# A change to a kernel

A Trainium2 kernel in raw Bass. Each change is traced through the code before it is run; then its result is given, and at the end why.

## The inputs

The reference program's inputs, by name, type and shape:

~~~text
x: float32 [6250, 256]
src: int32 [106250]
dst: int32 [106250]
edge_type_8: int32 [106250]
edge_weight1: float32 [106250, 1]
L0_gnn_weight: float32 [4, 256, 256]
L0_gnn_w_comp: float32 [8, 4]
L0_gnn_loop_weight: float32 [256, 256]
L0_gnn_h_bias: float32 [256]
L0_ffn_gate_w: float32 [256, 16]
L0_ffn_gate_b: float32 [16]
L0_ffn_w1: float32 [16, 256, 512]
L0_ffn_b1: float32 [16, 512]
L0_ffn_w2: float32 [16, 512, 256]
L0_ffn_b2: float32 [16, 256]
L0_ffn_gamma: float32 [256]
L0_ffn_beta: float32 [256]
~~~

## The kernel

This version passes the check below. Parts that the changes do not touch are left out, as marked.

~~~python
from contextlib import ExitStack
import concourse.bass as bass
from concourse import mybir
F32 = mybir.dt.float32
I32 = mybir.dt.int32
U32 = mybir.dt.uint32
ALU = mybir.AluOpType
ACT = mybir.ActivationFunctionType
AX = mybir.AxisListType
N_NODES = 6250
N_EDGES = 106250
D = 256
RELS = 8
BASES = 4
EXPERTS = 16
FF = 512
EPS = 1e-5
P = 128
TILE = 125
TILES = N_NODES // TILE
assert TILE * TILES == N_NODES
EDGE_COLS = 832
EDGES_PAD = P * EDGE_COLS
LAST_COLS = N_EDGES - (P - 1) * EDGE_COLS
BLOCK = 32
BLOCKS = EDGE_COLS // BLOCK
CHUNKS = 2
ROUND = CHUNKS * P
# ... lines 29 to 34 stand in the diff
MAX_ROUNDS = EDGES_PAD // ROUND + MIN_ROUNDS
WAVES = 2
WAVE_TILES = [23, 27]
WAVE_START = [0, 23]
assert sum(WAVE_TILES) == TILES
CAP = (-(-max(WAVE_TILES) * TILE // P) + 1) * P
REGIONS = EXPERTS * CAP
# ... lines 42 to 44 left out
MOE = [RING * (TILES - MIX_FROM),
       -(-((2 * WAVE_TILES[1] * TILE + EXPERTS * (P - 1)) // P) // RING) * RING]
assert MOE[0] >= (2 * WAVE_TILES[0] * TILE + EXPERTS * (P - 1)) // P
MOE_ALL = sum(MOE)
# ... lines 49 to 56 stand in the diff
def build(nc, x, src, dst, etype, eweight, basis, comp, loop_w, h_bias, gate_w, gate_b, w_cat,
          gamma, beta, out):
    ctx = ExitStack()
    with ctx:
        def sb(name, shape, dt=F32):
            return ctx.enter_context(nc.sbuf_tensor(name, shape, dt))
        def sem(name):
            return ctx.enter_context(nc.semaphore(name))
# ... lines 65 to 69 left out
        pair_d = dram("pair_d", (N_NODES, 2 * D))
        disp_d = [dram(f"disp{w}_d", (REGIONS + P + 1, D)) for w in range(WAVES)]
        moe_d = [dram(f"moe{w}_d", (MOE[w] * P, D)) for w in range(WAVES)]
        ident = sb("ident", [P, P])
        ones = sb("ones", [P, P])
        row0 = sb("row0", [P, P])
        before = sb("before", [P, P])
        zeros = sb("zeros", [P, D])
# ... lines 78 to 85 left out
        gam = sb("gam", [P, D])
        bet = sb("bet", [P, D])
        src_i = sb("src_i", [P, EDGE_COLS], I32)
        dst_i = sb("dst_i", [P, EDGE_COLS], I32)
        et_i = sb("et_i", [P, EDGE_COLS], I32)
        nrm = sb("nrm", [P, EDGE_COLS])
        meta = sb("meta", [P, EDGE_COLS, 3], I32)
        tail_meta = sb("tail_meta", [P, (META_ROWS - EDGES_PAD) // P, 3], I32)
        meta_f = meta[:, :, :].bitcast(F32)
        bmin = sb("bmin", [P, BLOCKS])
        bmax = sb("bmax", [P, BLOCKS])
        bid = sb("bid", [P, BLOCKS])
        bidr = sb("bidr", [P, BLOCKS])
        tlo = sb("tlo", [P, TILES])
        candA = sb("candA", [P, TILES, BLOCKS])
        candB = sb("candB", [P, TILES, BLOCKS])
        ends = sb("ends", [P, 2 * TILES])
        ends1 = sb("ends1", [2 * TILES, 1])
# ... lines 104 to 110 left out
        comp_s = sb("comp_s", [P, RELS * BASES])
        bas = sb("bas", [P, BASES, 2, D])
        w_rel = sb("w_rel", [P, 2, RELS, D])
        xin = [sb(f"xin{i}", [TILE, D]) for i in range(2)]
# ... lines 115 to 120 left out
        hr = [sb(f"hr{i}", [TILE, RELS * D]) for i in range(2)]
# ... lines 122 to 154 left out
        padr_i = [sb(f"padr_i{w}", [TILE, EXPERTS], I32) for w in range(WAVES)]
# ... lines 156 to 166 left out
        xd = [sb(f"xd{i}", [P, D]) for i in range(RING)]
        xdT = [sb(f"xdT{i}", [P, 2, P]) for i in range(RING)]
        w_s = [sb(f"w_s{i}", [P, W_COLS]) for i in range(RING)]
        hT = [sb(f"hT{i}", [P, 4, P]) for i in range(RING)]
# ... lines 171 to 187 stand in the diff
        h_p = bank[5:8]
        const_loaded = sem("const_loaded")
        edges_loaded = sem("edges_loaded")
        basis_loaded = sem("basis_loaded")
        pool_const = sem("pool_const")
        pads_set = sem("pads_set")
        zeros_set = sem("zeros_set")
        meta_built = sem("meta_built")
        nrm_copied = sem("nrm_copied")
        meta_stored = sem("meta_stored")
        zero_rows = sem("zero_rows")
        ends_ready = sem("ends_ready")
        ends_turned = sem("ends_turned")
        ends_max = sem("ends_max")
        ends_back = sem("ends_back")
        ranges_ready = sem("ranges_ready")
        w_ready = sem("w_ready")
        x_loaded = [sem(f"x_loaded{i}") for i in range(2)]
        var_ready = sem("var_ready")
        std_ready = sem("std_ready")
        xn_ready = sem("xn_ready")
# ... lines 209 to 217 left out
        gathered = [[sem(f"gathered{q}_{c}") for c in range(CHUNKS)] for q in range(PHASES)]
# ... lines 219 to 235 left out
        rank_done = sem("rank_done")
# ... lines 237 to 242 stand in the diff
        w_loaded = [sem(f"w_loaded{i}") for i in range(RING)]
# ... lines 244 to 250 left out
        moe_stored = [sem(f"moe_stored{w}") for w in range(WAVES)]
# ... lines 252 to 265 stand in the diff
            u1 = eng.snap((r >> (PHASES.bit_length() - 1)) + 1, min_val=1, max_val=TILES * MAX_ROUNDS)
            q = eng.snap(r & (PHASES - 1), min_val=0, max_val=PHASES - 1)
# ... lines 268 to 290 left out
        def all_tiles(eng, one, peel=False):
# ... lines 292 to 303 left out
            with eng.Fori(MIX_FROM + 1 + peel, TILES) as t:
# ... lines 305 to 316 stand in the diff
                             ).then_inc(edges_loaded, 16)
                sp.dma_start(dst_t[P - 1:P, 0:LAST_COLS],
                             src_t[(P - 1) * EDGE_COLS:N_EDGES].rearrange("(p c) -> p c", p=1)
                             ).then_inc(edges_loaded, 16)
# ... lines 321 to 325 left out
            sp.dma_start(gam[:, :], gamma.rearrange("(a o) -> a o", a=1).to_broadcast([P, D])).then_inc(const_loaded, 16)
            sp.dma_start(bet[:, :], beta.rearrange("(a o) -> a o", a=1).to_broadcast([P, D])).then_inc(const_loaded, 16)
            def load_x(t, i):
                sp.dma_start(xin[i][:, :], x[bass.ds(t * TILE, TILE), :]).then_inc(x_loaded[i], 16)
            def store_h(t, i):
                sp.wait_ge(xnT_ready, t + 1)
                sp.dma_start(xnT_d[bass.ds(t * P, P), :], xnT[i][:, :, :].rearrange("p k n -> p (k n)")
                             ).then_inc(xnT_stored[i], 16)
                sp.wait_ge(h_out_act, 2 * t + 2)
                sp.wait_ge(h_out_dve, 2 * t + 2)
                sp.dma_start(h_d[bass.ds(t * TILE * RELS, TILE * RELS), :].rearrange("(n r) o -> n (r o)", r=RELS),
                             hr[i][:, :]).then_inc(h_stored[i], 16)
            def store_edges():
                sp.wait_ge(meta_built, 1)
                sp.wait_ge(nrm_copied, 1)
                sp.dma_start(meta_d[0:EDGES_PAD, :].rearrange("(p c) f -> p (c f)", p=P),
                             meta[:, :, :].rearrange("p c f -> p (c f)")).then_inc(meta_stored, 16)
                sp.dma_start(meta_d[EDGES_PAD:META_ROWS, :].rearrange("(p c) f -> p (c f)", p=P),
                             tail_meta[:, :, :].rearrange("p c f -> p (c f)")).then_inc(meta_stored, 16)
# ... lines 345 to 361 stand in the diff
            sp.wait_ge(meta_stored, 32)
# ... lines 363 to 368 left out
            def load_meta(q, u1):
                e0 = sp.snap(edge, min_val=0, max_val=META_ROWS - ROUND)
                sp.wait_ge(phase_free[q], u1)
                sp.dma_start(m_s[q][:, :], meta_d[bass.ds(e0, ROUND), :].rearrange("(p c) f -> p (c f)", p=P)
                             ).then_inc(meta_loaded[q], 16)
                sp.reg_add(edge, edge, ROUND)
# ... lines 375 to 403 stand in the diff
            nc.gpsimd.memset(row0[:, :], 0.0)
# ... lines 405 to 426 left out
            pool.drain().then_inc(pool_const, 1)
# ... lines 428 to 439 left out
            def scatter(t, w):
# ... lines 441 to 443 left out
                for k in range(2):
                    nc.gpsimd.indirect_dma_start(
                        out=disp_d[w], out_offset=bass.IndirectOffsetOnAxis(ap=slots[:, k:k + 1], axis=0),
# ... lines 447 to 453 stand in the diff
            scatter(TILES - 2, 1)
            scatter(TILES - 1, 1)
            def gather_y(t, i, w):
                pool.wait_ge(sl_ready, t + 1)
# ... lines 458 to 479 stand in the diff
                nc.scalar.activation(sd[i][:, :], mv[i][:, 1:2], ACT.Sqrt, bias=eps[0:TILE, :]).then_inc(std_ready, 1)
            def act_h(t, i, warm):
                act.wait_ge(xnT_done, t + 1)
                if warm:
                    act.wait_ge(xnT_stored[i], (t // 2) * 16)
                nc.scalar.copy(xnT[i][:, :, :].rearrange("p k n -> p (k n)"), bank[4 + i][:, 0:2 * TILE]
                               ).then_inc(xnT_ready, 1)
            def act_out(t, i, warm):
                if warm:
                    act.wait_ge(h_stored[i], (t // 2) * 16)
                for j in (0, 2):
# ... lines 491 to 513 stand in the diff
                act.dma_start(xd[k][:, :], disp_d[w][bass.ds(row, P), :]).then_inc(xd_loaded[k], 16)
            def load_weights(i, k):
                word = act.value_load(moe_t[0:1, bass.ds(i, 1)], min_val=0, max_val=REGIONS * 32 + 31)
                expert = act.snap((word >> 1) & (EXPERTS - 1), min_val=0, max_val=EXPERTS - 1)
                act.dma_start(w_s[k][:, :], w_cat[bass.ds(expert * P, P), :], cond=(word & 1) == 1
                              ).then_inc(w_loaded[k], 16)
            def act_turn(i, k):
                act.wait_ge(xdT_done, i + 1)
                nc.scalar.copy(xdT[k][:, :, :].rearrange("p k n -> p (k n)"), xdT_p[:, 0:2 * P]).then_inc(xdT_ready, 1)
            def act_relu(i, k):
                act.wait_ge(mm1_done, i + 1)
                for f in range(4):
                    last = nc.scalar.activation(hT[k][:, f, :], h_p[k][:, f * P:(f + 1) * P], ACT.Relu,
                                                bias=w_s[k][:, W_B1 + f:W_B1 + f + 1])
                last.then_inc(hT_ready, 1)
            def store_rows(i, k, w, j):
                act.wait_ge(yo_ready, i + 1)
                act.dma_start(moe_d[w][bass.ds(j * P, P), :], yo[k][:, :]).then_inc(yo_stored[k], 16)
            def finish_std(t):
                act.wait_ge(var2_ready, t + 1)
                nc.scalar.activation(sd_c[:, :], mv_c[:, 1:2], ACT.Sqrt, bias=eps[0:TILE, :]).then_inc(std2_ready, 1)
            def finish_send(t, warm):
                act.wait_ge(xn2_ready, t + 1)
                if warm:
                    for k in range(2):
                        act.wait_ge(sent[k], t * 16)
                nc.scalar.copy(send[:, :], pair[:, 1, :]).then_inc(send_ready, 1)
# ... lines 541 to 543 left out
            def finish_turn(t):
                act.wait_ge(x2T_done, t + 1)
                nc.scalar.copy(xn2T[:, :, :].rearrange("p k n -> p (k n)"), x2T_p[:, 0:2 * TILE]).then_inc(x2T_ready, 1)
            def act_tile(t, w1, w2, m, warm, last=False):
# ... lines 548 to 560 left out
                if not last:
                    act.wait_ge(agg_open, t + 1)
                    act.dma_start(xT_c[:, :], xnT_d[bass.ds(t * P + P, P), :]).then_inc(xTc_loaded, 16)
# ... lines 564 to 568 left out
                act.dma_start(x_c[:, :], x[bass.ds(t * TILE, TILE), :]).then_inc(xc_loaded, 16)
# ... lines 570 to 587 left out
            act.wait_ge(moe_table, 1)
            for k in range(2):
                act.wait_ge(sent[k], 16 * w1)
            with act.Fori(w1 + 2, MIX_FROM) as t:
                act_tile(t, 1, 1, None, True)
                for j in range(EXPERTS // GAP_TILES):
                    e = (t - (w1 + 2)) * (EXPERTS // GAP_TILES) + j
                    r = act.value_load(padr_i[0][0:1, bass.ds(e, 1)], min_val=0, max_val=REGIONS - P)
                    act.dma_start(disp_d[0][bass.ds(r, P), :], zeros[:, :]).then_inc(gaps_zeroed, 16)
            act.wait_ge(gaps_zeroed, 16 * EXPERTS)
# ... lines 598 to 601 left out
            with act.Fori(MIX_FROM + 1, TILES - 1) as t:
                act_tile(t, 1, 1, t - MIX_FROM, True)
            act_tile(TILES - 1, 1, 1, ITERS_A - 1, True, last=True)
# ... lines 605 to 619 stand in the diff
            load_weights(MOE[0], 0)
            def e_std(t, i):
# ... lines 622 to 631 stand in the diff
                    seam = isinstance(m, int) and m == 0
                    act_turn(s, k)
                    if ahead:
# ... lines 635 to 640 left out
                    if ahead or k < RING - 1:
# ... lines 642 to 649 stand in the diff
            act.nop(nofuse=True).then_inc(moe_stored[0], 1)
            with act.Fori(1, ITERS_B - 1) as m:
# ... lines 652 to 655 left out
            store_rows(MOE_ALL - 1, RING - 1, 1, MOE[1] - 1)
# ... lines 657 to 670 stand in the diff
            v.memset(src_i[96:P, :], 0).then_inc(pads_set, 1)
            v.memset(dst_i[96:P, :], NO_NODE).then_inc(pads_set, 1)
            v.memset(et_i[96:P, :], 0).then_inc(pads_set, 1)
            v.memset(nrm[96:P, :], 0.0).then_inc(pads_set, 1)
# ... lines 675 to 681 left out
                v.memset(seen[w][:, :], 0.0)
# ... lines 683 to 703 stand in the diff
                dve.drain()
                v.bn_aggr(mv[i][:, :], st[i][:, :]).then_inc(var_ready, 1)
            def dve_xn(t, i):
                dve.wait_ge(std_ready, t + 1)
                v.reciprocal(rs[i][:, :], sd[i][:, :])
                dve.drain()
                v.tensor_scalar(xn[i][:, :], xin[i][:, :], mv[i][:, 0:1], rs[i][:, :], ALU.subtract, ALU.mult
                                ).then_inc(xn_ready, 1)
            def dve_out(t, i, warm):
                if warm:
                    dve.wait_ge(h_stored[i], (t // 2) * 16)
# ... lines 715 to 744 stand in the diff
                v.tensor_scalar(has[:, :], er[:, 0:TILES], 0.5, None, ALU.is_ge)
                v.tensor_scalar(fst[:, :], er[:, 0:TILES], -1.0, BIG, ALU.mult, ALU.add)
                dve.drain()
                v.tensor_tensor(fst[:, :], fst[:, :], has[:, :], ALU.mult)
                dve.drain()
                v.tensor_scalar(start_t[:, :], fst[:, :], float(BLOCK), None, ALU.mult)
                v.tensor_tensor(rnf[:, :], er[:, TILES:2 * TILES], fst[:, :], ALU.subtract)
                dve.drain()
                v.tensor_scalar(rni[:, :], rnf[:, :], float(ROUND // BLOCK - 1), None, ALU.add)
                dve.drain()
                v.tensor_scalar(rni[:, :], rni[:, :], (ROUND // BLOCK).bit_length() - 1, None,
                                ALU.arith_shift_right)
# ... lines 757 to 781 stand in the diff
                dve.wait_ge(meta_loaded[q], u1 * 16)
                for c in range(CHUNKS):
                    last = v.tensor_scalar(hot[q][:, c, :], iota_n[:, :], m_f[q][:, 3 * c + 1:3 * c + 2],
                                           m_f[q][:, 3 * c + 2:3 * c + 3], ALU.is_equal, ALU.mult)
                last.then_inc(hot_ready[q], 1)
            def residual(t, warm):
# ... lines 788 to 796 left out
                v.bn_aggr(mv_c[:, :], st_c[:, :]).then_inc(var2_ready, 1)
            def norm2(t):
# ... lines 799 to 804 left out
                v.tensor_tensor(pair[:, 0, :], pair[:, 0, :], bet[0:TILE, :], ALU.add).then_inc(pair_ready, 1)
            def pick(t):
# ... lines 807 to 819 left out
                v.tensor_tensor(both[0:TILE, :], oh[:, 0, :], oh[:, 1, :], ALU.add).then_inc(both_ready, 1)
            def place(t, w, warm):
                dve.wait_ge(rank_done, t + 1)
                if warm:
                    for k in range(2):
                        dve.wait_ge(sent[k], t * 16)
# ... lines 826 to 836 left out
            def add_b2(i, k, warm, uses=0):
# ... lines 838 to 840 left out
                v.tensor_tensor(yo[k][:, :], y_p[:, 0:D], w_s[k][:, W_B2:W_B2 + D], ALU.add).then_inc(yo_ready, 1)
            def expert_table(w):
                n, at = MOE[w], w * MOE[0]
                dve.wait_ge(count_done, w + 1)
                v.tensor_copy(cnt[:, :], rank_p[0:TILE, 64 + 32 * w:64 + 32 * w + EXPERTS])
# ... lines 846 to 852 stand in the diff
                dve.drain()
                v.tensor_tensor_scan(cum[:, :], ones[0:TILE, 0:EXPERTS], nt_f[:, :], 0.0, ALU.mult, ALU.add)
                v.tensor_scalar(step[:, :], nt_f[:, :], -float(P), float(CAP), ALU.mult, ALU.add)
# ... lines 856 to 876 left out
                dve.drain().then_inc(moe_table, 1)
# ... lines 878 to 932 left out
            v.reciprocal(wt[:, 0, :], wden[:, :])
            dve.drain()
            v.tensor_tensor(wt[:, 1, :], wt[:, 1, :], wt[:, 0, :], ALU.mult)
# ... lines 936 to 967 stand in the diff
                    buf = (k - 2) % RING
# ... lines 969 to 980 stand in the diff
            with dve.Fori(2, ITERS_B) as m:
                b_iteration(m)
# ... lines 983 to 1013 stand in the diff
            def turn(dst_p, rows_, n):
                for k in range(2):
                    last = nc.tensor.transpose(dst_p[:, k * n:(k + 1) * n], rows_[:, k * P:(k + 1) * P],
                                               ident[0:n, 0:n])
                return last
            pe.wait_ge(pool_const, 1)
            def pe_turn(t, i):
                pe.wait_ge(xn_ready, t + 1)
                turn(bank[4 + i], xn[i], TILE).then_inc(xnT_done, 1)
# ... lines 1023 to 1028 stand in the diff
                        pe.wait_ge(h_out_dve, 2 * t - 1 + j // 2)
                    for k in range(2):
                        last = mm(bank[j][0:TILE, :], xnT[i][:, k, :],
                                  w_rel[:, k, 2 * j:2 * j + 2, :].rearrange("p r o -> p (r o)"),
# ... lines 1033 to 1055 stand in the diff
            pe.wait_ge(const_loaded, 96)
# ... lines 1057 to 1080 left out
            def count(w):
                pe.wait_ge(slots_ready, WAVE_START[w] + WAVE_TILES[w])
                mm(rank_p[0:TILE, 64 + 32 * w:64 + 32 * w + EXPERTS], ones[:, 0:TILE], seen[w][:, :],
                   start=True, stop=True).then_inc(count_done, 1)
            def turn_rows(i, k, use):
                pe.wait_ge(xd_loaded[k], (use + 1) * 16)
# ... lines 1087 to 1089 left out
            def up(i, k, use):
                pe.wait_ge(xdT_ready, i + 1)
                pe.wait_ge(w_loaded[k], (use + 1) * 16)
# ... lines 1093 to 1114 left out
            def pe_tile(t, w1, w2, m, warm):
# ... lines 1116 to 1138 left out
                mm(agg[0:TILE, 0:D], row0[:, 0:TILE], hb[:, :], start=False, stop=True).then_inc(agg_done, 1)
# ... lines 1140 to 1175 left out
~~~

## The check

Each version is built for the chip and then run in the instruction-level simulator with its race detector on. The run must end, and the outputs must be finite and agree with the reference within bounds. A version can fail by a data race, a semaphore race, a deadlock, NaN or inf, wrong values, a read of memory that it has not written, or a refusal by the build. The simulator fills memory that was never written with NaN and refuses most reads of bytes that still belong to an earlier tile.

## Change 1, to the kernel above

~~~diff
--- before.py
+++ after.py
@@ -29,6 +29,8 @@
 META_ROWS = EDGES_PAD + ROUND * 8
 NO_NODE = N_NODES + TILE - 1
 BIG = float(P * BLOCKS)
+B_FROM = 10
+ENDS_AT = 7
 PHASES = 8
 SINGLE = 7
 MIN_ROUNDS = SINGLE + 1
@@ -49,8 +51,10 @@
 ITERS_A = MOE[0] // RING
 ITERS_B = MOE[1] // RING
 assert WAVE_TILES[0] <= ITERS_B
-E_USES = [WAVE_TILES[0] + (WAVE_TILES[1] + 1) // 2, WAVE_TILES[1] // 2]
-assert WAVE_TILES[1] % 2 == 1
+E_BUFS = 4
+E_FIRST = WAVE_TILES[0] - 1
+E_PAIRS = (TILES - E_FIRST) // 2
+assert E_FIRST + 2 * E_PAIRS == TILES and E_PAIRS % 2 == 0
 W_B1 = 2 * FF + 4 * D
 W_B2 = W_B1 + 4
 W_COLS = W_B2 + D
@@ -171,17 +175,16 @@
         yo = [sb(f"yo{i}", [P, D]) for i in range(RING)]
         wt = sb("wt", [TILE, 2, TILES])
         wden = sb("wden", [TILE, TILES])
-        sl_e = [sb(f"sl_e{i}", [TILE, 2], I32) for i in range(2)]
-        y_e = [[sb(f"y_e{i}_{k}", [TILE, D]) for k in range(2)] for i in range(2)]
-        pr_e = [sb(f"pr_e{i}", [TILE, 2, D]) for i in range(2)]
-        acc_e = [sb(f"acc_e{i}", [TILE, D]) for i in range(2)]
-        o_e = [sb(f"o_e{i}", [TILE, D]) for i in range(2)]
-        st_e = [sb(f"st_e{i}", [TILE, 6]) for i in range(2)]
-        mv_e = [sb(f"mv_e{i}", [TILE, 2]) for i in range(2)]
-        sd_e = [sb(f"sd_e{i}", [TILE, 1]) for i in range(2)]
-        rs_e = [sb(f"rs_e{i}", [TILE, 1]) for i in range(2)]
-        nm_e = [sb(f"nm_e{i}", [TILE, 1]) for i in range(2)]
-        z_e = [sb(f"z_e{i}", [TILE, D]) for i in range(2)]
+        sl_e = [sb(f"sl_e{i}", [TILE, 2], I32) for i in range(E_BUFS)]
+        y_e = [[w_rel[0:TILE, k, i, :] for k in range(2)] for i in range(E_BUFS)]
+        acc_e = [w_rel[0:TILE, 0, E_BUFS + i, :] for i in range(E_BUFS)]
+        o_e = [w_rel[0:TILE, 1, E_BUFS + i, :] for i in range(E_BUFS)]
+        xb_e = [hr[0][:, i * D:(i + 1) * D] for i in range(E_BUFS)]
+        ln_e = [hr[0][:, (E_BUFS + i) * D:(E_BUFS + i + 1) * D] for i in range(E_BUFS)]
+        st_e = [sb(f"st_e{i}", [TILE, 6]) for i in range(E_BUFS)]
+        mv_e = [sb(f"mv_e{i}", [TILE, 2]) for i in range(E_BUFS)]
+        sd_e = [sb(f"sd_e{i}", [TILE, 1]) for i in range(E_BUFS)]
+        rs_e = [sb(f"rs_e{i}", [TILE, 1]) for i in range(E_BUFS)]
         bank = [ctx.enter_context(nc.psum_tensor(f"bank{i}", [P, 512], F32)) for i in range(8)]
         agg = bank[0]
         x2T_p, lg_p, rank_p, y_p, xdT_p = bank[1], bank[2], bank[2], bank[3], bank[4]
@@ -237,6 +240,7 @@
         slots_ready = sem("slots_ready")
         sent = [sem(f"sent{k}") for k in range(2)]
         count_done = sem("count_done")
+        region_ends = sem("region_ends")
         moe_table = sem("moe_table")
         gaps_zeroed = sem("gaps_zeroed")
         xd_loaded = [sem(f"xd_loaded{i}") for i in range(RING)]
@@ -252,14 +256,13 @@
         exp_done = sem("exp_done")
         gap_ready = sem("gap_ready")
         sl_ready = sem("sl_ready")
-        y_loaded = [[sem(f"y_loaded{i}_{k}") for k in range(2)] for i in range(2)]
-        pr_loaded = [sem(f"pr_loaded{i}") for i in range(2)]
+        y_loaded = [[sem(f"y_loaded{i}_{k}") for k in range(2)] for i in range(E_BUFS)]
+        ln_loaded = [sem(f"ln_loaded{i}") for i in range(E_BUFS)]
+        xb_loaded = [sem(f"xb_loaded{i}") for i in range(E_BUFS)]
         mixed = sem("mixed")
         std3_ready = sem("std3_ready")
-        scale_ready = sem("scale_ready")
-        z_ready = sem("z_ready")
         o_ready = sem("o_ready")
-        o_stored = [sem(f"o_stored{i}") for i in range(2)]
+        o_stored = [sem(f"o_stored{i}") for i in range(E_BUFS)]
         block = ctx.enter_context(nc.Block())
         def by_phase(eng, counter, body):
             r = eng.snap(counter, min_val=0, max_val=TILES * MAX_ROUNDS)
@@ -305,12 +308,12 @@
                 one(t, 1, 1, t - MIX_FROM, True)
         @block.sync
         def _(sp):
+            for i in range(2):
+                sp.dma_start(xin[i][:, :], x[i * TILE:(i + 1) * TILE, :]).then_inc(x_loaded[i], 16)
             sp.dma_start(bas[:, :, :, :].rearrange("p b k o -> p (b k) o"),
                          basis.rearrange("b (k p) o -> p (b k) o", p=P)).then_inc(basis_loaded, 16)
             sp.dma_start(comp_s[:, :], comp.rearrange("(a r) b -> a (r b)", a=1).to_broadcast([P, RELS * BASES])
                          ).then_inc(basis_loaded, 16)
-            for i in range(2):
-                sp.dma_start(xin[i][:, :], x[i * TILE:(i + 1) * TILE, :]).then_inc(x_loaded[i], 16)
             sp.wait_ge(pads_set, 4)
             for dst_t, src_t in ((src_i, src), (dst_i, dst), (et_i, etype), (nrm, eweight)):
                 sp.dma_start(dst_t[0:P - 1, :], src_t[0:(P - 1) * EDGE_COLS].rearrange("(p c) -> p c", p=P - 1)
@@ -345,17 +348,20 @@
                 for w in range(WAVES):
                     sp.dma_start(disp_d[w][REGIONS:REGIONS + P, :], zeros[:, :]).then_inc(zero_rows, 16)
             def b_tile(t, i):
-                sp.wait_ge(xn_ready, t + 1)
-                load_x(t + 2, i)
+                sp.wait_ge(xn_ready, t + 2)
+                load_x(t + 3, 1 - i)
                 store_h(t, i)
+            sp.wait_ge(xn_ready, 1)
+            load_x(2, 0)
             b_tile(0, 0)
             b_tile(1, 1)
             store_edges()
-            with sp.Fori(1, TILES // 2 - 1) as m:
+            with sp.Fori(1, TILES // 2 - 2) as m:
                 for i in range(2):
                     b_tile(2 * m + i, i)
-            for i in range(2):
-                store_h(TILES - 2 + i, i)
+            b_tile(TILES - 4, 0)
+            for i in range(3):
+                store_h(TILES - 3 + i, 1 - i % 2)
             for i in range(2):
                 sp.wait_ge(xnT_stored[i], 16 * (TILES // 2))
                 sp.wait_ge(h_stored[i], 16 * (TILES // 2))
@@ -375,29 +381,46 @@
             with sp.Fori(0, TILES) as t:
                 sp.reg_mov(edge, sp.value_load(start_t[0:1, bass.ds(t, 1)], min_val=0, max_val=EDGES_PAD))
                 tile_rounds(sp, rnd, t, load_meta)
-            def load_pair(t, i):
-                sp.dma_start(pr_e[i][:, :, :].rearrange("n a o -> n (a o)"), pair_d[bass.ds(t * TILE, TILE), :]
-                             ).then_inc(pr_loaded[i], 16)
+            sp.wait_ge(region_ends, 2)
+            for k in range(2):
+                sp.wait_ge(sent[k], 16 * TILES)
+            for e in range(0, EXPERTS // 2):
+                r = sp.value_load(padr_i[1][0:1, e:e + 1], min_val=0, max_val=REGIONS - P)
+                sp.dma_start(disp_d[1][bass.ds(r, P), :], zeros[:, :]).then_inc(gaps_zeroed, 16)
+            def load_ln(t, i):
+                sp.dma_start(ln_e[i], pair_d[bass.ds(t * TILE, TILE), D:2 * D]).then_inc(ln_loaded[i], 16)
+            def load_xb(t, i):
+                sp.dma_start(xb_e[i], pair_d[bass.ds(t * TILE, TILE), 0:D]).then_inc(xb_loaded[i], 16)
             def store_out(t, i):
                 sp.wait_ge(o_ready, t + 1)
-                sp.dma_start(out[bass.ds(t * TILE, TILE), :], o_e[i][:, :]).then_inc(o_stored[i], 16)
+                sp.dma_start(out[bass.ds(t * TILE, TILE), :], o_e[i]).then_inc(o_stored[i], 16)
             sp.wait_ge(pair_stored, 16 * TILES)
-            load_pair(0, 0)
-            with sp.Fori(0, WAVE_TILES[0]) as t:
+            for i in range(1, E_BUFS):
+                load_ln(E_FIRST + i, i)
+                load_xb(E_FIRST + i, i)
+            load_ln(0, 0)
+            load_xb(0, 0)
+            with sp.Fori(0, E_FIRST) as t:
                 store_out(t, 0)
-                load_pair(t + 1, 0)
-            first = WAVE_START[1]
-            load_pair(first + 1, 1)
-            with sp.Fori(0, (WAVE_TILES[1] - 3) // 2) as m:
-                for i in range(2):
-                    store_out(2 * m + first + i, i)
-                    load_pair(2 * m + first + 2 + i, i)
-            store_out(TILES - 3, 0)
-            load_pair(TILES - 1, 0)
-            store_out(TILES - 2, 1)
-            store_out(TILES - 1, 0)
-            sp.wait_ge(o_stored[0], 16 * E_USES[0])
-            sp.wait_ge(o_stored[1], 16 * E_USES[1])
+                load_ln(t + 1, 0)
+                load_xb(t + 1, 0)
+            def out_pair(m, q, ahead):
+                t = E_FIRST + 2 * m
+                if ahead:
+                    sp.wait_ge(mixed, t + 2)
+                    for b in range(2):
+                        load_ln(t + 4 + b, 2 * q + b)
+                for b in range(2):
+                    store_out(t + b, 2 * q + b)
+                    if ahead:
+                        load_xb(t + 4 + b, 2 * q + b)
+            with sp.Fori(0, E_PAIRS // 2 - 1) as j:
+                for q in range(2):
+                    out_pair(2 * j + q, q, True)
+            for q in range(2):
+                out_pair(E_PAIRS - 2 + q, q, False)
+            for i in range(E_BUFS):
+                sp.wait_ge(o_stored[i], 16 * (E_PAIRS // 2 + (E_FIRST if i == 0 else 0)))
         @block.gpsimd
         def _(pool):
             nc.gpsimd.memset(ident[:, :], 0.0)
@@ -447,7 +470,7 @@
                         in_=send[:, :], in_offset=None).then_inc(sent[k], 16)
             def pool_tile(t, w1, w2, m, warm):
                 def between(p):
-                    if p == 1 and w2 is not None:
+                    if p == SINGLE - 1 and w2 is not None:
                         scatter(t - 2, w2)
                 tile_rounds(pool, rnd, t, gather, between)
             all_tiles(pool, pool_tile)
@@ -458,22 +481,20 @@
                 pool.nop(nofuse=True)
                 for k in range(2):
                     nc.gpsimd.indirect_dma_start(
-                        out=y_e[i][k][:, :], out_offset=None, in_=moe_d[w],
+                        out=y_e[i][k], out_offset=None, in_=moe_d[w],
                         in_offset=bass.IndirectOffsetOnAxis(ap=sl_e[i][:, k:k + 1], axis=0),
                     ).then_inc(y_loaded[i][k], 16)
             pool.wait_ge(moe_stored[0], 1)
-            with pool.Fori(0, WAVE_TILES[0]) as t:
+            with pool.Fori(0, E_FIRST + 1) as t:
                 gather_y(t, 0, 0)
             pool.wait_ge(moe_stored[1], 1)
-            with pool.Fori(0, WAVE_TILES[1] // 2) as m:
-                for i in range(2):
-                    gather_y(2 * m + WAVE_START[1] + i, i, 1)
-            gather_y(TILES - 1, 0, 1)
+            for i in range(1, E_BUFS):
+                gather_y(E_FIRST + i, i, 1)
+            with pool.Fori(0, E_PAIRS // 2 - 1) as j:
+                for i in range(E_BUFS):
+                    gather_y(E_BUFS * j + E_FIRST + E_BUFS + i, i, 1)
         @block.scalar
         def _(act):
-            act.wait_ge(edges_loaded, 128)
-            nc.scalar.copy(meta_f[:, :, 2], nrm[:, :])
-            act.drain().then_inc(nrm_copied, 1)
             act.wait_ge(zeros_set, 1)
             def act_std(t, i):
                 act.wait_ge(var_ready, t + 1)
@@ -491,23 +512,25 @@
                     act.wait_ge(h_done, 4 * t + j + 1)
                     nc.scalar.copy(hr[i][:, j * 512:(j + 1) * 512], bank[j][0:TILE, :]).then_inc(h_out_act, 1)
             act_std(0, 0)
+            act_std(1, 1)
             act_h(0, 0, False)
-            act_std(1, 1)
-            act_h(1, 1, False)
-            act_out(0, 0, False)
-            act_std(2, 0)
-            act_h(2, 0, True)
-            act_out(1, 1, False)
-            with act.Fori(1, TILES // 2 - 1) as m:
-                for i in range(2):
-                    t = 2 * m + i
-                    act_std(t + 1, 1 - i)
-                    act_h(t + 1, 1 - i, True)
-                    act_out(t, i, True)
-            act_std(TILES - 1, 1)
-            act_h(TILES - 1, 1, True)
-            act_out(TILES - 2, 0, True)
-            act_out(TILES - 1, 1, True)
+            for t in range(TILES):
+                if t == B_FROM:
+                    with act.Fori(B_FROM // 2, TILES // 2 - 1) as m:
+                        for i in range(2):
+                            act_std(2 * m + i + 2, i)
+                            act_h(2 * m + i + 1, 1 - i, True)
+                            act_out(2 * m + i, i, True)
+                if t < B_FROM or t >= TILES - 2:
+                    if t + 2 < TILES:
+                        act_std(t + 2, t % 2)
+                    if t + 1 < TILES:
+                        act_h(t + 1, (t + 1) % 2, t >= 1)
+                    act_out(t, t % 2, t >= 2)
+                    if t == 0:
+                        act.wait_ge(edges_loaded, 128)
+                        nc.scalar.copy(meta_f[:, :, 2], nrm[:, :])
+                        act.drain().then_inc(nrm_copied, 1)
             def load_rows(i, k, w):
                 word = act.value_load(moe_t[0:1, bass.ds(i, 1)], min_val=0, max_val=REGIONS * 32 + 31)
                 row = act.snap(word >> 5, min_val=0, max_val=REGIONS + 1)
@@ -605,15 +628,16 @@
             finish_std(TILES - 1)
             finish_send(TILES - 1, True)
             finish_turn(TILES - 1)
-            act.wait_ge(moe_table, 2)
-            for k in range(2):
-                act.wait_ge(sent[k], 16 * TILES)
-            with act.Fori(0, EXPERTS) as e:
-                r = act.value_load(padr_i[1][0:1, bass.ds(e, 1)], min_val=0, max_val=REGIONS - P)
-                act.dma_start(disp_d[1][bass.ds(r, P), :], zeros[:, :]).then_inc(gaps_zeroed, 16)
             act.wait_ge(gap_ready, 1)
             nc.scalar.activation(wt[:, 1, :], gap[:, :], ACT.Exp).then_inc(exp_done, 1)
             nc.scalar.activation(sd_e[0][:, :], eps[0:TILE, :], ACT.Sqrt)
+            act.wait_ge(region_ends, 2)
+            for k in range(2):
+                act.wait_ge(sent[k], 16 * TILES)
+            for e in range(EXPERTS // 2, EXPERTS):
+                r = act.value_load(padr_i[1][0:1, e:e + 1], min_val=0, max_val=REGIONS - P)
+                act.dma_start(disp_d[1][bass.ds(r, P), :], zeros[:, :]).then_inc(gaps_zeroed, 16)
+            act.wait_ge(moe_table, 2)
             act.wait_ge(gaps_zeroed, 16 * EXPERTS * WAVES)
             for k in range(RING):
                 load_rows(MOE[0] + k, k, 1)
@@ -622,10 +646,6 @@
                 act.wait_ge(mixed, t + 1)
                 nc.scalar.activation(sd_e[i][:, :], mv_e[i][:, 1:2], ACT.Sqrt, bias=eps[0:TILE, :]
                                      ).then_inc(std3_ready, 1)
-            def e_scale(t, i):
-                act.wait_ge(scale_ready, t + 1)
-                nc.scalar.activation(z_e[i][:, :], acc_e[i][:, :], ACT.Identity, bias=nm_e[i][:, :],
-                                     scale=rs_e[i][:, :]).then_inc(z_ready, 1)
             def b_iteration(m, ahead):
                 for k in range(RING):
                     s = RING * m + MOE[0] + k
@@ -642,8 +662,6 @@
                         load_weights(s + 1, (k + 1) % RING)
                     if k == 0 and not seam:
                         e_std(m - 1, 0)
-                    if k == 1 and not seam:
-                        e_scale(m - 1, 0)
             b_iteration(0, True)
             for k in range(RING):
                 act.wait_ge(yo_stored[k], 16 * (ITERS_A + (1 if k == 0 else 0)))
@@ -657,14 +675,9 @@
             for k in range(RING):
                 act.wait_ge(yo_stored[k], 16 * (ITERS_A + ITERS_B))
             act.nop(nofuse=True).then_inc(moe_stored[1], 1)
-            e_std(WAVE_TILES[0] - 1, 0)
-            e_scale(WAVE_TILES[0] - 1, 0)
-            with act.Fori(0, WAVE_TILES[1] // 2) as m:
-                for i in range(2):
-                    e_std(2 * m + WAVE_START[1] + i, i)
-                    e_scale(2 * m + WAVE_START[1] + i, i)
-            e_std(TILES - 1, 0)
-            e_scale(TILES - 1, 0)
+            with act.Fori(0, E_PAIRS // 2) as j:
+                for i in range(E_BUFS):
+                    e_std(E_BUFS * j + E_FIRST + i, i)
         @block.vector
         def _(dve):
             v = nc.vector
@@ -683,21 +696,7 @@
             v.memset(tail_meta[:, :, :], 0)
             dve.drain().then_inc(zeros_set, 1)
             v.memset(tail_meta[:, :, :].bitcast(F32)[:, :, 1], float(NO_NODE))
-            dve.wait_ge(basis_loaded, 32)
-            for b in range(BASES):
-                for r in range(RELS):
-                    c = comp_s[:, r * BASES + b:r * BASES + b + 1]
-                    if b == 0:
-                        v.tensor_scalar(w_rel[:, :, r, :], bas[:, b, :, :], c, None, ALU.mult)
-                    else:
-                        v.scalar_tensor_tensor(w_rel[:, :, r, :], bas[:, b, :, :], c, w_rel[:, :, r, :],
-                                               ALU.mult, ALU.add)
-                dve.drain()
-            dve.drain().then_inc(w_ready, 1)
-            dve.wait_ge(edges_loaded, 128)
-            v.scalar_tensor_tensor(meta[:, :, 0], src_i[:, :], float(RELS), et_i[:, :], ALU.mult, ALU.add)
-            v.tensor_copy(meta_f[:, :, 1], dst_i[:, :])
-            dve.drain().then_inc(meta_built, 1)
+            dve.wait_ge(pool_const, 1)
             def dve_x(t, i):
                 dve.wait_ge(x_loaded[i], (t // 2 + 1) * 16)
                 v.bn_stats(st[i][:, :], xin[i][:, :])
@@ -715,30 +714,50 @@
                 for j in (1, 3):
                     dve.wait_ge(h_done, 4 * t + j + 1)
                     v.tensor_copy(hr[i][:, j * 512:(j + 1) * 512], bank[j][0:TILE, :]).then_inc(h_out_dve, 1)
-            def edge_ranges():
-                v.tensor_reduce(bmin[:, :], meta_f[:, :, 1].rearrange("p (b e) -> p b e", e=BLOCK), AX.X, ALU.min)
-                v.tensor_reduce(bmax[:, :], meta_f[:, :, 1].rearrange("p (b e) -> p b e", e=BLOCK), AX.X, ALU.max)
-                dve.wait_ge(pool_const, 1)
-                dve.drain()
-                t_b = tlo[:, :].unsqueeze(2).to_broadcast([P, TILES, BLOCKS])
-                v.tensor_tensor(candA[:, :, :], bmax[:, :].unsqueeze(1).to_broadcast([P, TILES, BLOCKS]), t_b,
-                                ALU.is_ge)
-                v.tensor_tensor(candB[:, :, :], bmin[:, :].unsqueeze(1).to_broadcast([P, TILES, BLOCKS]), t_b,
-                                ALU.subtract)
-                dve.drain()
+            def relation_weights(j):
+                for b in range(BASES):
+                    for r in (2 * j, 2 * j + 1):
+                        c = comp_s[:, r * BASES + b:r * BASES + b + 1]
+                        if b == 0:
+                            v.tensor_scalar(w_rel[:, :, r, :], bas[:, b, :, :], c, None, ALU.mult)
+                        else:
+                            v.scalar_tensor_tensor(w_rel[:, :, r, :], bas[:, b, :, :], c, w_rel[:, :, r, :],
+                                                   ALU.mult, ALU.add)
+                    dve.drain()
+                dve.drain().then_inc(w_ready, 1)
+            t_b = tlo[:, :].unsqueeze(2).to_broadcast([P, TILES, BLOCKS])
+            def over_tiles(a):
+                return a[:, :].unsqueeze(1).to_broadcast([P, TILES, BLOCKS])
+            def edge_records():
+                dve.wait_ge(edges_loaded, 128)
+                v.scalar_tensor_tensor(meta[:, :, 0], src_i[:, :], float(RELS), et_i[:, :], ALU.mult, ALU.add)
+                v.tensor_copy(meta_f[:, :, 1], dst_i[:, :])
+                dve.drain().then_inc(meta_built, 1)
+            def block_ends():
+                by_block = meta_f[:, :, 1].rearrange("p (b e) -> p b e", e=BLOCK)
+                v.tensor_reduce(bmin[:, :], by_block, AX.X, ALU.min)
+                v.tensor_reduce(bmax[:, :], by_block, AX.X, ALU.max)
+                dve.drain()
+            def reaches_up():
+                v.tensor_tensor(candA[:, :, :], over_tiles(bmax), t_b, ALU.is_ge)
+                v.tensor_tensor(candB[:, :, :], over_tiles(bmin), t_b, ALU.subtract)
+                dve.drain()
+            def may_hold():
                 v.scalar_tensor_tensor(candA[:, :, :], candB[:, :, :], TILE - 0.5, candA[:, :, :], ALU.is_lt, ALU.mult)
                 dve.drain()
-                v.tensor_tensor(candB[:, :, :], candA[:, :, :],
-                                bidr[:, :].unsqueeze(1).to_broadcast([P, TILES, BLOCKS]), ALU.mult)
-                dve.drain()
+                v.tensor_tensor(candB[:, :, :], candA[:, :, :], over_tiles(bidr), ALU.mult)
+                dve.drain()
+            def first_blocks():
                 v.tensor_reduce(ends[:, 0:TILES], candB[:, :, :], AX.X, ALU.max)
                 dve.drain()
-                v.tensor_tensor(candB[:, :, :], candA[:, :, :],
-                                bid[:, :].unsqueeze(1).to_broadcast([P, TILES, BLOCKS]), ALU.mult)
-                dve.drain()
+                v.tensor_tensor(candB[:, :, :], candA[:, :, :], over_tiles(bid), ALU.mult)
+                dve.drain()
+            def last_blocks():
                 v.tensor_reduce(ends[:, TILES:2 * TILES], candB[:, :, :], AX.X, ALU.max).then_inc(ends_ready, 1)
+            def over_partitions():
                 dve.wait_ge(ends_turned, 1)
                 v.tensor_reduce(ends1[:, :], bank[6][0:2 * TILES, 0:P], AX.X, ALU.max).then_inc(ends_max, 1)
+            def tile_ranges():
                 dve.wait_ge(ends_back, 1)
                 v.tensor_copy(er[:, :], bank[7][0:1, 0:2 * TILES])
                 dve.drain()
@@ -757,25 +776,29 @@
                 dve.drain()
                 v.tensor_scalar(rounds_t[:, :], rni[:, :], float(MIN_ROUNDS), None, ALU.max)
                 dve.drain().then_inc(ranges_ready, 1)
-            dve_x(0, 0)
-            dve_xn(0, 0)
-            dve_x(1, 1)
-            dve_xn(1, 1)
-            edge_ranges()
-            dve_out(0, 0, False)
-            dve_x(2, 0)
-            dve_xn(2, 0)
-            dve_out(1, 1, False)
-            with dve.Fori(1, TILES // 2 - 1) as m:
-                for i in range(2):
-                    t = 2 * m + i
-                    dve_x(t + 1, 1 - i)
-                    dve_xn(t + 1, 1 - i)
-                    dve_out(t, i, True)
-            dve_x(TILES - 1, 1)
-            dve_xn(TILES - 1, 1)
-            dve_out(TILES - 2, 0, True)
-            dve_out(TILES - 1, 1, True)
+            parts = [edge_records, block_ends, reaches_up, may_hold, first_blocks, last_blocks, over_partitions,
+                     tile_ranges]
+            assert len(parts) <= B_FROM
+            for t in range(2):
+                dve_x(t, t)
+                dve_xn(t, t)
+            dve.wait_ge(basis_loaded, 32)
+            for j in range(RELS // 2):
+                relation_weights(j)
+            for t in range(TILES):
+                if t == B_FROM:
+                    with dve.Fori(B_FROM // 2, TILES // 2 - 1) as m:
+                        for i in range(2):
+                            dve_x(2 * m + i + 2, i)
+                            dve_xn(2 * m + i + 2, i)
+                            dve_out(2 * m + i, i, True)
+                if t < B_FROM or t >= TILES - 2:
+                    if t + 2 < TILES:
+                        dve_x(t + 2, t % 2)
+                        dve_xn(t + 2, t % 2)
+                    dve_out(t, t % 2, t >= 2)
+                    if t < len(parts):
+                        parts[t]()
             rnd = dve.alloc_register("rnd_dve")
             dve.reg_mov(rnd, 0)
             def one_hots(q, u1):
@@ -846,7 +869,7 @@
                 dve.drain()
                 v.tensor_tensor(padr_i[w][:, :], cnt[:, :], region[0:TILE, :], ALU.add)
                 v.tensor_scalar(cnt_i[:, :], cnt[:, :], float(P - 1), None, ALU.add)
-                dve.drain()
+                dve.drain().then_inc(region_ends, 1)
                 v.tensor_scalar(nt_i[:, :], cnt_i[:, :], P.bit_length() - 1, None, ALU.arith_shift_right)
                 dve.drain()
                 v.tensor_copy(nt_f[:, :], nt_i[:, :])
@@ -936,32 +959,33 @@
             def ready_slots(t, i):
                 dve.drain()
                 v.tensor_copy(sl_e[i][:, :], moe_row[:, bass.ds(t * 2, 2)]).then_inc(sl_ready, 1)
-            def mix(t, i, use):
-                for k in range(2):
-                    dve.wait_ge(y_loaded[i][k], (use + 1) * 16)
-                dve.wait_ge(pr_loaded[i], (use + 1) * 16)
-                v.scalar_tensor_tensor(acc_e[i][:, :], y_e[i][0][:, :], wt[:, 0, bass.ds(t, 1)], pr_e[i][:, 1, :],
-                                       ALU.mult, ALU.add)
-                dve.drain()
-                v.scalar_tensor_tensor(acc_e[i][:, :], y_e[i][1][:, :], wt[:, 1, bass.ds(t, 1)], acc_e[i][:, :],
-                                       ALU.mult, ALU.add)
-                dve.drain()
-                v.bn_stats(st_e[i][:, :], acc_e[i][:, :])
-                dve.drain()
-                v.bn_aggr(mv_e[i][:, :], st_e[i][:, :]).then_inc(mixed, 1)
-            def scales(t, i):
-                dve.wait_ge(std3_ready, t + 1)
-                v.reciprocal(rs_e[i][:, :], sd_e[i][:, :])
-                dve.drain()
-                v.scalar_tensor_tensor(nm_e[i][:, :], mv_e[i][:, 0:1], -1.0, rs_e[i][:, :], ALU.mult, ALU.mult
-                                       ).then_inc(scale_ready, 1)
-            def emit(t, i, use):
-                dve.wait_ge(z_ready, t + 1)
-                v.tensor_tensor(z_e[i][:, :], z_e[i][:, :], gam[0:TILE, :], ALU.mult)
-                dve.drain()
-                if not (isinstance(use, int) and use == 0):
-                    dve.wait_ge(o_stored[i], use * 16)
-                v.tensor_tensor(o_e[i][:, :], z_e[i][:, :], pr_e[i][:, 0, :], ALU.add).then_inc(o_ready, 1)
+            def mix(tiles):
+                for t, i, use in tiles:
+                    dve.wait_ge(ln_loaded[i], (use + 1) * 16)
+                    dve.wait_ge(y_loaded[i][0], (use + 1) * 16)
+                    v.scalar_tensor_tensor(acc_e[i], y_e[i][0], wt[:, 0, bass.ds(t, 1)], ln_e[i], ALU.mult, ALU.add)
+                dve.drain()
+                for t, i, use in tiles:
+                    dve.wait_ge(y_loaded[i][1], (use + 1) * 16)
+                    v.scalar_tensor_tensor(acc_e[i], y_e[i][1], wt[:, 1, bass.ds(t, 1)], acc_e[i], ALU.mult, ALU.add)
+                dve.drain()
+                for t, i, use in tiles:
+                    v.bn_stats(st_e[i][:, :], acc_e[i])
+                dve.drain()
+                for t, i, use in tiles:
+                    v.bn_aggr(mv_e[i][:, :], st_e[i][:, :]).then_inc(mixed, 1)
+            def emit(tiles):
+                for t, i, use in tiles:
+                    v.scalar_tensor_tensor(acc_e[i], acc_e[i], mv_e[i][:, 0:1], gam[0:TILE, :], ALU.subtract, ALU.mult)
+                    dve.wait_ge(std3_ready, t + 1)
+                    v.reciprocal(rs_e[i][:, :], sd_e[i][:, :])
+                dve.drain()
+                for t, i, use in tiles:
+                    dve.wait_ge(xb_loaded[i], (use + 1) * 16)
+                    if not (isinstance(use, int) and use == 0):
+                        dve.wait_ge(o_stored[i], use * 16)
+                    v.scalar_tensor_tensor(o_e[i], acc_e[i], rs_e[i][:, :], xb_e[i], ALU.mult, ALU.add
+                                           ).then_inc(o_ready, 1)
             def b_iteration(m):
                 seam = isinstance(m, int) and m == 0
                 for k in range(RING):
@@ -969,12 +993,10 @@
                     add_b2(RING * m + MOE[0] + k - 2, buf, True, m + ITERS_A + (0 if k == 2 else -1))
                     if not seam:
                         if k == 0:
-                            mix(m - 1, 0, m - 1)
+                            mix([(m - 1, 0, m - 1)])
                             ready_slots(m, 0)
-                        if k == 1:
-                            scales(m - 1, 0)
                         if k == 2:
-                            emit(m - 1, 0, m - 1)
+                            emit([(m - 1, 0, m - 1)])
             ready_slots(0, 0)
             b_iteration(0)
             b_iteration(1)
@@ -983,31 +1005,26 @@
             assert WAVE_TILES[0] == ITERS_B
             add_b2(MOE_ALL - 2, RING - 2, True, ITERS_A + ITERS_B - 1)
             add_b2(MOE_ALL - 1, RING - 1, True, ITERS_A + ITERS_B - 1)
-            t0, u0 = WAVE_START[1], WAVE_TILES[0]
-            mix(t0 - 1, 0, u0 - 1)
-            ready_slots(t0, 0)
-            ready_slots(t0 + 1, 1)
-            scales(t0 - 1, 0)
-            emit(t0 - 1, 0, u0 - 1)
-            def two_tiles(m, ahead):
-                mix(t0 + 1 + 2 * m, 1, m)
+            def pair_of(m, j, q):
+                return [(E_FIRST + 2 * m + b, 2 * q + b, j + (E_FIRST if q == b == 0 else 0)) for b in range(2)]
+            def e_pair(j, q, ahead):
+                m = 2 * j + q
+                mix(pair_of(m, j, q))
                 if ahead:
-                    ready_slots(t0 + 3 + 2 * m, 1)
-                emit(t0 + 2 * m, 0, u0 + m)
-                scales(t0 + 1 + 2 * m, 1)
-                mix(t0 + 2 + 2 * m, 0, u0 + m + 1)
-                if ahead:
-                    ready_slots(t0 + 4 + 2 * m, 0)
-                emit(t0 + 1 + 2 * m, 1, m)
-                scales(t0 + 2 + 2 * m, 0)
-            mix(t0, 0, u0)
-            ready_slots(t0 + 2, 0)
-            scales(t0, 0)
-            two_tiles(0, True)
-            with dve.Fori(1, WAVE_TILES[1] // 2 - 1) as m:
-                two_tiles(m, True)
-            two_tiles(WAVE_TILES[1] // 2 - 1, False)
-            emit(TILES - 1, 0, E_USES[0] - 1)
+                    for t, i, _ in pair_of(m + 2, j + 1, q):
+                        ready_slots(t, i)
+                if not (isinstance(m, int) and m == 0):
+                    emit(pair_of(m - 1, j if q else j - 1, 1 - q))
+            for i in range(1, E_BUFS):
+                ready_slots(E_FIRST + i, i)
+            for m in range(4):
+                e_pair(m // 2, m % 2, True)
+            with dve.Fori(2, E_PAIRS // 2 - 1) as j:
+                for q in range(2):
+                    e_pair(j, q, True)
+            for q in range(2):
+                e_pair(E_PAIRS // 2 - 1, q, False)
+            emit(pair_of(E_PAIRS - 1, E_PAIRS // 2 - 1, 1))
         @block.tensor
         def _(pe):
             mm = nc.tensor.matmul
@@ -1023,6 +1040,8 @@
             def pe_h(t, i, warm):
                 pe.wait_ge(xnT_ready, t + 1)
                 for j in range(4):
+                    if isinstance(t, int) and t == 0:
+                        pe.wait_ge(w_ready, j + 1)
                     if warm and j in (0, 2):
                         pe.wait_ge(h_out_act, 2 * t - 1 + j // 2)
                     if warm and j in (1, 3):
@@ -1033,23 +1052,23 @@
                                   start=(k == 0), stop=(k == 1))
                     last.then_inc(h_done, 1)
             pe_turn(0, 0)
-            pe.wait_ge(w_ready, 1)
-            pe_turn(1, 1)
-            pe_h(0, 0, False)
-            pe.wait_ge(ends_ready, 1)
-            nc.tensor.transpose(bank[6][0:2 * TILES, 0:P], ends[:, :], ident[:, :]).then_inc(ends_turned, 1)
-            pe.wait_ge(ends_max, 1)
-            nc.tensor.transpose(bank[7][0:1, 0:2 * TILES], ends1[:, :], ident[0:2 * TILES, 0:2 * TILES]
-                                ).then_inc(ends_back, 1)
-            pe_turn(2, 0)
-            pe_h(1, 1, True)
-            with pe.Fori(1, TILES // 2 - 1) as m:
-                for i in range(2):
-                    pe_turn(2 * m + i + 1, 1 - i)
-                    pe_h(2 * m + i, i, True)
-            pe_turn(TILES - 1, 1)
-            pe_h(TILES - 2, 0, True)
-            pe_h(TILES - 1, 1, True)
+            for t in range(TILES):
+                if t == B_FROM:
+                    with pe.Fori(B_FROM // 2, TILES // 2 - 1) as m:
+                        for i in range(2):
+                            pe_turn(2 * m + i + 1, 1 - i)
+                            pe_h(2 * m + i, i, True)
+                if t < B_FROM or t >= TILES - 2:
+                    if t + 1 < TILES:
+                        pe_turn(t + 1, (t + 1) % 2)
+                    if t == ENDS_AT:
+                        pe.wait_ge(ends_ready, 1)
+                        nc.tensor.transpose(bank[6][0:2 * TILES, 0:P], ends[:, :], ident[:, :]).then_inc(ends_turned, 1)
+                    if t == ENDS_AT + 1:
+                        pe.wait_ge(ends_max, 1)
+                        nc.tensor.transpose(bank[7][0:1, 0:2 * TILES], ends1[:, :], ident[0:2 * TILES, 0:2 * TILES]
+                                            ).then_inc(ends_back, 1)
+                    pe_h(t, t % 2, t >= 1)
             for q in range(PHASES):
                 pe.nop(nofuse=True).then_inc(phase_free[q], 1)
             pe.wait_ge(zeros_set, 1)
~~~

### Trace

1. Hunks in order.
- Constants: `B_FROM`=10, `ENDS_AT`=7, `E_BUFS`=4, `E_FIRST`=22, `E_PAIRS`=14.
- `y_e`, `acc_e`, `o_e` become views of `w_rel`, and `xb_e`, `ln_e` views of `hr[0]`.
- New semaphores `region_ends`, `ln_loaded`, `xb_loaded`. `scale_ready` and `z_ready` go.
- Sync: x loads first, `b_tile` one tile further ahead, half of the wave-1 gap zeroing, new pair loads and stores.
- Pool: the scatter moves to `p == 6`, gathers use four buffers.
- Scalar: first phase reordered, `nrm` copy after tile 0, gap zeroing of experts 8..15, `e_scale` removed.
- Vector: `relation_weights` in four parts, `edge_records` and the former `edge_ranges` in eight parts together, new `mix` and `emit`.
- Tensor: `w_ready` waited per j, `ends` transposes at t=7 and t=8.

2. Buffer reuse with the deeper lookahead. Is `xin[i]` overwritten early? `b_tile(t)` waits `xn_ready >= t + 2`, so `dve_xn(t+1)` has read the buffer of parity t+1 that `load_x(t + 3, 1 - i)` fills. The loop covers t=2..45 and `b_tile(46, 0)` loads tile 49. The stores of 47, 48, 49 use buffers 1, 0, 1, giving 25 stores each, equal to `TILES // 2`.

3. Is `xn[i]` overwritten while the transposes read it? `dve_xn(t+2)` must follow `pe_turn(t)`. For t≥1 it follows `dve_out(t-1)`, which waits `h_done >= 4(t-1)+2`. `pe_h(t-1)` comes after `pe_turn(t)` in tensor order, and matmuls complete in order. For t=0, `dve_xn(2, 0)` precedes `dve_out(0)`. It waits `std_ready >= 3` from `act_std(2, 0)`, which comes after `act_h(0)`, and `act_h(0)` waited `xnT_done >= 1`. The first trip is covered by that chain. `mv[0]` and `sd[0]` are ordered through `std_ready` and `var_ready` with drains between.

4. PSUM banks 4 and 5. `pe_turn(t+1)` writes `bank[4+i]`, last read by `act_h(t-1)`. `pe_h(t-1)` waited `xnT_ready >= t` earlier on the tensor queue, which orders it. `xnT[i]` rewritten by `act_h(t+1)` was read by `pe_h(t-1)`, and `xnT_done >= t+2` comes from a transpose behind it.

5. Can the first phase form a cycle? Tensor t=0: `pe_turn(0)`, `pe_turn(1)`, then `pe_h(0)` waits `w_ready` 1..4. Vector gives these before it needs any `h_done`. Scalar `act_std(2)` needs `var_ready` 3, from `dve_x(2)`, which needs `load_x(2, 0)` after `xn_ready` 1. `b_tile(1)` needs `xn_ready` 3 and `h_out` 4. `store_edges` needs `meta_built` (part 0, after `dve_out(0)`) and `nrm_copied` (after `act_out(0)`). Neither needs a later load: `dve_x(4)` needs tile 4, loaded in `b_tile(1)`. Every wait has an earlier supplier.

6. The `ends` exchange. `ends_ready` comes from part 5, after `dve_out(5)`, which needs no later tensor work than `pe_h(5)`. Tensor waits for it at t=7. Part 6 follows `dve_out(6)` and waits `ends_turned`. Tensor at t=7 first needs `xn_ready` 9 for `pe_turn(8)`, given by `dve_xn(8)` in vector trip 6, before part 6. Part 7 waits `ends_back`. Tensor at t=8 needs `xn_ready` 10 from trip 7 and `ends_max` from part 6, both earlier. Part 7 does not block `pe_h(7)`. Banks 6 and 7 are free in this phase, and `tlo`, `bid` are covered by `dve.wait_ge(pool_const, 1)`.

7. Aliases of `w_rel`. The last reader is `pe_h(49)`. The first new writer is `gather_y(0, 0, 0)`, after `moe_stored[0]`, raised by scalar long after `act_out(49)` waited `h_done >= 199`. The j=3 matmul (count 200) reads relations 6, 7. `dve_out(49)` waits 200 on vector, and both `sl_ready` and the `o_e` writes come later from vector. Slices `[k, 0..3]`, `[0, 4..7]` and `[1, 4..7]` are disjoint, each 125×256.

8. Aliases of `hr[0]`. Eight slices of 256 fill its 2048 columns. Its last reader is the DMA of `store_h(48, 0)`, and sync waits `h_stored[0] >= 400` before any `load_ln`.

9. Gap zeroing. `padr_i[1]` is written before `dve.drain().then_inc(region_ends, 1)`, and both issuers wait 2 and `sent[k] >= 800`. Which wave-1 increments can mix with wave 0 on `gaps_zeroed`? Scalar waits 256 around `MIX_FROM`. Sync issues only after `sent >= 800`, which needs `finish_send(49)`, later on scalar. The final wait of 512 is the full total of 32 DMAs, so no partial sum meets it. The writes overlap no scatter still in flight, and target rows `cnt + region` differ per expert as before. Sync reaches this block after its `tile_rounds` loop, which does not depend on it.

10. Sync loads in the final phase. Buffer 0: `load_ln(0)`, then `load_ln(t+1)` after `o_ready >= t+1`, which follows `mix` and `emit` of tile t. It gets 23 loads (tiles 0..22), matching use 22 and the wait 23·16. Buffers 1..3 are preloaded with tiles 23..25. `out_pair(0, 0)` waits `mixed >= 24`: tiles 0..21 give 22, tiles 22 and 23 give 24, so `ln_e[0]`, `ln_e[1]` have been read. `load_xb(t+4+b)` follows `o_ready >= t+b+1`. The last ahead pair m=11 loads 48, 49. The final `o_stored` counts are 7 and 29.

11. Vector order in `e_pair`: mix(0), slots 26, 27; mix(1), slots 28, 29, emit(0); mix(2), and so on. `sl_ready` counts are 1..23 for tiles 0..22, then 23..25, then ascending, so count t+1 names tile t. Is `sl_e[i]` rewritten under a gather? `ready_slots(t+4)` follows the mix that waited both `y_loaded` of tile t. The gather of t+4 into `y_e[i]` waits that `sl_ready`, issued after a drain behind the mix. Uses: e_pair(0,1) emits `pair_of(0, 0, 0)`, e_pair(1,0) emits `pair_of(1, 0, 1)`, e_pair(1,1) emits use 23 and 1. Use 0 occurs only in unrolled trips. mix(2) needs `ln` 26, supplied once `mixed` 24 and sync's `store_out(21)` are passed.

12. Tile 22 and the waves. It is gathered from `moe_d[0]` as the 23rd trip, after `sl_ready` 23 from `ready_slots(22, 0)` in `b_iteration(22)`. Scalar `e_std` covers 0..21 in `b_iteration` (the last call sits in lines left out) and 22..49 after `moe_stored[1]`. emit(0) needs `std3_ready` 24, and mix(1) needs gathers 24, 25 after `moe_stored[1]`, which scalar raises before those `e_std`. `sd_e[i]` rewrite for t+4 waits `mixed`, which follows emit(t). `mv_e[i]` rewrite follows emit's `std3_ready` wait.

13. Same-engine neighbours in `emit`. The first instruction reads `mv_e[i][:, 0:1]`, written by `bn_aggr`, before the `std3_ready` wait. In `b_iteration` and in ahead pairs the drain of `ready_slots` lies between. The Trainium skill, "VectorE: DVE Perf Modes", warns that a same-engine read after write needs a fence. e_pair(6,0) has no `ready_slots`: mix(12), then emit(11), whose `mv_e[2..3]` came from mix(11), several drains earlier. e_pair(6,1): mix(13), then emit(12), with drains behind mix(12). The closing `emit(pair_of(13, 6, 1))` reads `mv_e[2]` from mix(13), and emit(12) with its `dve.drain()` lies between. All reads are fenced. The arithmetic is ((acc − mean)·gam)·rs + xb, the same product as before. All SBUF inputs start at partition 0.

14. The scatter at `p == 6` stays inside the seven single rounds. The bodies of `tile_rounds` and `act_tile` are left out, so its waits cannot be traced.

15. No traced wait lacks a supplier, and each aliased region is written after its last old reader. The riskiest new access is the early read of `mv_e` in the closing `emit`, closed by the `dve.drain()` in emit(12). Next come the loads into `hr[0]`, closed by `sp.wait_ge(h_stored[i], 16 * (TILES // 2))`. The version is expected to pass.

Verdict before the run: it passes the check (chance of passing: 66 in 100).

### Result

The version failed with a data race.

~~~text
RaceCondition: Single-core race (core 0)
WRITE(w_rel) without proper synchronization with prior op READ(w_rel) which is DVE instruction #2759, but this WRITE is only synchronized with DVE instructions through #2758.
Prior Instruction I-19577 : DVE TensorScalarPtr wait:S[o_stored0]>=352 out=[dt.float32@w_rel_set+3072:[[4096, 125], [1, 256]]] in=[dt.float32@w_rel_set+1024:[[4096, 125], [1, 256]], dt.float32@rs_e0_set:[[1, 125], [1, 1]], dt.float32@hr0_set:[[2048, 125], [1, 256]]] op0=AluOpType.mult reverse0=False op1=AluOpType.add reverse1=False apply_transpose=False is_tensor_scalar_addr=False is_scalar_tensor_tensor=True is_tensor_tensor_scan=False negate_second_output=False  update:S[o_ready]++1
Current Instruction I-19582 : DVE TensorScalarPtr wait:S[y_loaded0_0]>=384 out=[dt.float32@w_rel_set+1024:[[4096, 125], [1, 256]]] in=[dt.float32@w_rel_set:[[4096, 125], [1, 256]], dt.float32@wt_set+26:[[100, 125], [1, 1]], dt.float32@hr0_set+1024:[[2048, 125], [1, 256]]] op0=AluOpType.mult reverse0=False op1=AluOpType.add reverse1=False apply_transpose=False is_tensor_scalar_addr=False is_scalar_tensor_tensor=True is_tensor_tensor_scan=False negate_second_output=False 
~~~

## Trying a fix

The message names a write after read on the Vector engine. Instruction #2759 waits `o_stored0` for 352 = 22·16, so it is the last instruction of `emit` for tile 22, reading `acc_e[0]` (`w_rel` offset 1024). The writer waits `y_loaded0_0` for 384 = 24·16, and `wt` offset 26 makes it the opening of `mix` for tile 26. `e_pair(0, 1)` ends with emit(0) and `e_pair(1, 0)` begins with mix(2), with no drain between. The gather wait and `load_ln`'s `mixed` wait both precede that read. Single-tile trips are covered, since `load_ln(t + 1, 0)` follows `o_ready`. The pairwise order sets it off, in every later pair too. A drain before each pair's `mix` covers unrolled, looped and last pairs.

~~~diff
--- before.py
+++ after.py
@@ -1010,4 +1010,5 @@
             def e_pair(j, q, ahead):
                 m = 2 * j + q
+                dve.drain()
                 mix(pair_of(m, j, q))
                 if ahead:
~~~

The new drain finishes both reads of `acc_e` in the preceding `emit` before the next `mix` writes that pair's buffers, on either parity and across the loop's back edge. It changes no semaphore count and waits on no other engine, so it adds no cycle. The remaining risk is a second race later in the pair phase that this one hid; the recounted reuse of `mv_e`, `sd_e`, `rs_e`, `ln_e` and `xb_e` shows none. Chance of passing: 88 in 100.

The patched version passed the check.

The run confirms that the drain ahead of each pair's `mix` closes the race and that no later fault appears; the patched version was not run on a chip. It cures the fault and keeps the whole change. The drains before mix(0) and mix(1) are not needed: the first is covered by `ln_loaded`, the second follows no `emit`. A drain at the end of `emit`, or `load_ln` after `store_out`, would also serve, untested.

## Why change 1 failed

The rule comes from the message: queue order on the Vector engine does not order one compute instruction's write after an earlier one's read, and a drain or a semaphore chain must. Before the change `emit` read `z_e`, and it waited `z_ready`, so ScalarE had finished with `acc_e` before the next `mix`. On a chip the harm is unclear (not run): the Trainium skill, "VectorE: DVE Perf Modes", measures stale data for a same-engine read after write, which is the opposite order.

The trace in hindsight. Step 13 is titled "Same-engine neighbours in `emit`" but checks only the reads of `mv_e` and concludes "All reads are fenced". It never looked at what follows the last instruction of `emit`. Step 11 had already written "emit(0); mix(2)" side by side and checked reuse of `sl_e` and `y_e` and the supply of `ln`. `acc_e`, which both touch, was not visited.

The unchecked assumption was that the waits in `mix` imply `o_ready`. That holds in `b_iteration`, where `load_ln(t + 1, 0)` follows `store_out(t, 0)`. Step 10 itself noted that `out_pair(0, 0)` waits `mixed >= 24` for its `ln` loads. Set beside the buffer numbers in `pair_of`, these lines show the race.

The counts in steps 2, 9 and 10 recount correctly. Step 15 named the wrong access as riskiest.

To carry over. When stages on one engine are re-pipelined over shared buffers, check each stage boundary for a write to a buffer that an earlier stage on that engine may still be reading because no drain has come since the read, and find the drain or semaphore chain between them. Check it again wherever a load's wait moves to an earlier semaphore.
